# A change to a kernel

A Trainium2 kernel in raw Bass for eight cores. Each change is traced through the code before it is run; then its result is given, and at the end why.

## The inputs

From the reference program:

~~~python
kernel_name = 'mk_recurrent_d1_jaxref_1024_e2ddec'
def setup_inputs(seed: int = 0):
    np.random.seed(seed)
    _w = jnp.asarray
    def _L0_attn_setup():
        import jax, jax.numpy as jnp
        import numpy as np
        D_MODEL = 1024
        N_HEAD = 16
        HEAD_DIM = D_MODEL // N_HEAD
        def _split_heads(x):
            B, L, D = x.shape
            return x.reshape(B, L, N_HEAD, HEAD_DIM).transpose(0, 2, 1, 3)
        key = jax.random.key(seed)
        ks = jax.random.split(key, 11)
        B, L = (1, 2048)
        s = 1.0 / np.sqrt(D_MODEL)
        return {'q': jax.random.normal(ks[0], (B, L, D_MODEL), jnp.float32), 'k': jax.random.normal(ks[1], (B, L, D_MODEL), jnp.float32), 'v': jax.random.normal(ks[2], (B, L, D_MODEL), jnp.float32), 'w_q': jax.random.normal(ks[3], (D_MODEL, D_MODEL), jnp.float32) * s, 'b_q': jax.random.normal(ks[4], (D_MODEL,), jnp.float32) * s, 'w_k': jax.random.normal(ks[5], (D_MODEL, D_MODEL), jnp.float32) * s, 'b_k': jax.random.normal(ks[6], (D_MODEL,), jnp.float32) * s, 'w_v': jax.random.normal(ks[7], (D_MODEL, D_MODEL), jnp.float32) * s, 'b_v': jax.random.normal(ks[8], (D_MODEL,), jnp.float32) * s, 'w_o': jax.random.normal(ks[9], (D_MODEL, D_MODEL), jnp.float32) * s, 'b_o': jax.random.normal(ks[10], (D_MODEL,), jnp.float32) * s}
    _L0_attn_in = _L0_attn_setup()
    def _L0_ffn_setup():
        import jax, jax.numpy as jnp
        import numpy as np
        TOP_K = 8
        CAPACITY = 512
        def _silu(x):
            return x * jax.nn.sigmoid(x)
        key = jax.random.key(seed)
        ks = jax.random.split(key, 7)
        B, S, H, E, I, Is = (2, 1024, 1024, 64, 512, 2048)
        s = 0.05
        return {'hidden_states': jax.random.normal(ks[0], (B, S, H), jnp.float32), 'gate_w': jax.random.normal(ks[1], (H, E), jnp.float32) * s, 'shared_gate_w': jax.random.normal(ks[2], (H, 1), jnp.float32) * s, 'shared_gate_up_w': jax.random.normal(ks[3], (H, 2 * Is), jnp.float32) * s, 'shared_down_w': jax.random.normal(ks[4], (Is, H), jnp.float32) * s, 'expert_gate_up_w': jax.random.normal(ks[5], (E, H, 2 * I), jnp.float32) * s, 'expert_down_w': jax.random.normal(ks[6], (E, I, H), jnp.float32) * s}
    _L0_ffn_in = _L0_ffn_setup()
    _d = {
        "L0_attn_q": _L0_attn_in["q"],
        "L0_attn_k": _L0_attn_in["k"],
        "L0_attn_v": _L0_attn_in["v"],
        "L0_attn_w_q": _L0_attn_in["w_q"],
        "L0_attn_b_q": _L0_attn_in["b_q"],
        "L0_attn_w_k": _L0_attn_in["w_k"],
        "L0_attn_b_k": _L0_attn_in["b_k"],
        "L0_attn_w_v": _L0_attn_in["w_v"],
        "L0_attn_b_v": _L0_attn_in["b_v"],
        "L0_attn_w_o": _L0_attn_in["w_o"],
        "L0_attn_b_o": _L0_attn_in["b_o"],
        "L0_ffn_gate_w": _L0_ffn_in["gate_w"],
        "L0_ffn_shared_gate_w": _L0_ffn_in["shared_gate_w"],
        "L0_ffn_shared_gate_up_w": _L0_ffn_in["shared_gate_up_w"],
        "L0_ffn_shared_down_w": _L0_ffn_in["shared_down_w"],
        "L0_ffn_expert_gate_up_w": _L0_ffn_in["expert_gate_up_w"],
        "L0_ffn_expert_down_w": _L0_ffn_in["expert_down_w"],
    }
    _x0 = _d["L0_attn_q"]
    _d["L0_attn_q"] = jax.random.normal(jax.random.fold_in(jax.random.key(seed), 1), (8, 4096, 1024), dtype=_x0.dtype)
    del _x0
    return _d
~~~

## The kernel

This version passes the check below. Parts that the changes do not touch are left out, as marked.

~~~python
import numpy as np
import ml_dtypes
import concourse.bass as bass
import concourse.mybir as mybir
from concourse.bass import IndirectOffsetOnAxis
from concourse.bass_utils import run_bass_kernel_spmd
F32 = mybir.dt.float32
BF16 = mybir.dt.bfloat16
I32 = mybir.dt.int32
ALU = mybir.AluOpType
AF = mybir.ActivationFunctionType
AXX = mybir.AxisListType.X
D = 1024
T = 32768
TC = 4096
NT = 32
GT = 256
NB = 8
KVL = 2048
NH = 16
# ... lines 21 to 27 stand in the diff
SCRATCH = 16384
EARLY = 12
XW = D // 2 + E
NPB = 6
class Steps:
# ... lines 33 to 37 left out
    def done(self, ins, sem=None):
        sem = self.own if sem is None else sem
        self.counted[sem] = self.counted.get(sem, 0) + 1
        ins.then_inc(sem, 1)
        self.last = (sem, self.counted[sem])
        return self.last
    def settle(self, step=None):
        step = self.last if step is None else step
        if step is not None:
            self.eng.wait_ge(step[0], step[1])
def build_nc():
# ... lines 49 to 60 left out
    d_bv = nc.dram_tensor("b_v", [1, D], F32, kind="ExternalInput").ap()
    d_bo = nc.dram_tensor("b_o", [1, D], F32, kind="ExternalInput").ap()
    d_gw = nc.dram_tensor("gate_w", [D, E], F32, kind="ExternalInput").ap()
    d_sgw = nc.dram_tensor("sgw", [D, 1], F32, kind="ExternalInput").ap()
    d_sguw = nc.dram_tensor("sguw", [D, 4096], F32, kind="ExternalInput").ap()
    d_sdw = nc.dram_tensor("sdw", [2048, D], F32, kind="ExternalInput").ap()
    d_egu = nc.dram_tensor("egu", [E, D, D], F32, kind="ExternalInput").ap()
    d_edw = nc.dram_tensor("edw", [E, 512, D], F32, kind="ExternalInput").ap()
    d_cm = nc.dram_tensor("cmask", [128, 8], F32, kind="ExternalInput").ap()
    d_am = nc.dram_tensor("amat", [128, 1024], F32, kind="ExternalInput").ap()
    d_out = nc.dram_tensor("out", [TC, D], F32, kind="ExternalOutput").ap()
    d_xn = nc.dram_tensor("xn_scr", [TC + 128, XW], F32, kind="Internal").ap()
    d_xnfm = nc.dram_tensor("xnfm_scr", [D, TC], BF16, kind="Internal").ap()
# ... lines 74 to 80 stand in the diff
    c_id_b = nc.inline_tensor(np.eye(128).astype(ml_dtypes.bfloat16), name="c_id_b")
    c_one_b = nc.inline_tensor(np.ones((128, 128)).astype(ml_dtypes.bfloat16), name="c_one_b")
    c_mean = nc.inline_tensor(np.full((128, 128), 1.0 / D, np.float32), name="c_mean")
    c_tok = nc.inline_tensor((PAY - np.arange(TC)).astype(np.float32).reshape(NT, 128).T.copy(),
                             name="c_tok")
    c_dum = nc.inline_tensor(np.stack([TC + np.arange(128), PAY - TC - np.arange(128)],
                                      axis=1).astype(np.float32), name="c_dum")
# ... lines 88 to 90 left out
        def al(self, name, shape, dtype, align=64):
            itm = {F32: 4, BF16: 2, I32: 4}[dtype]
            per_part = int(np.prod(shape[1:])) * itm
            off = (self.cur + align - 1) // align * align
            self.cur = off + per_part
            return nc.alloc_sbuf_tensor_at(name, list(shape), dtype, offset=off)
    BASE = (nc.sbuf_base + 63) // 64 * 64
    TOP = nc.sbuf_top
    P = Alloc(BASE)
    s_id_f = P.al("s_id_f", [128, 128], F32)
    s_id_b = P.al("s_id_b", [128, 128], BF16)
    s_one_b = P.al("s_one_b", [128, 128], BF16)
# ... lines 103 to 111 left out
    s_dum = P.al("s_dum", [128, 2], F32)
    s_cst = P.al("s_cst", [128, 8], F32)
    s_tokid = P.al("s_tokid", [128, E], I32)
# ... lines 115 to 124 left out
    L_vm = a.al("L_vm", [64, TC], F32)
    s_vm = a.al("s_vm", [64, EARLY // 2 * 128], F32)
    L_a16 = a.al("L_a16", [64, 128], F32)
    L_vld = a.al("L_vld", [128, E], F32)
    L_val = a.al("L_val", [128, E], F32)
    L_tok = a.al("L_tok", [128, E], F32)
# ... lines 131 to 147 left out
    R_o8 = [a.al(f"R_o8{i}", [128, K8], F32) for i in range(2)]
# ... lines 149 to 157 left out
    R_W = [a.al(f"R_W{i}", [128, E], F32) for i in range(2)]
    R_v2 = [a.al(f"R_v2{i}", [128, E], F32) for i in range(2)]
# ... lines 160 to 166 stand in the diff
    A_base = a.cur
    A_w = [a.al(f"A_w{i}", [128, 8 * D], BF16) for i in range(2)]
# ... lines 169 to 173 left out
    A_brep = a.al("A_brep", [128, D], F32)
# ... lines 175 to 190 stand in the diff
    a = Alloc(G_base)
# ... lines 192 to 234 left out
    pbC = nc.alloc_psum_tensor("pbC", [128, 512], F32)
    pbD = nc.alloc_psum_tensor("pbD", [128, 512], F32)
    pbE = nc.alloc_psum_tensor("pbE", [128, 512], F32)
    pbF = nc.alloc_psum_tensor("pbF", [128, 512], F32)
    pb = [pbA[:, 0:512], pbA[:, 512:1024], pbB[:, 0:512], pbB[:, 512:1024],
          pbC[:], pbD[:]]
# ... lines 241 to 246 left out
    def sem(name):
        if name not in named:
            named[name] = spare.pop() if spare else nc.alloc_semaphore(name)
        return named[name]
# ... lines 251 to 268 left out
    with nc.Block() as block:
        @block.sync
        def _(sp):
# ... lines 272 to 274 left out
            sp.dma_start(out=s_id_f[:], in_=c_id_f.ap()).then_inc(cst_ld, 16)
            sp.dma_start(out=s_id_b[:], in_=c_id_b.ap()).then_inc(cst_ld, 16)
            sp.dma_start(out=s_one_b[:], in_=c_one_b.ap()).then_inc(cst_ld, 16)
            sp.dma_start(out=s_tok[:], in_=c_tok.ap()).then_inc(cst_ld, 16)
            sp.dma_start(out=s_dum[:], in_=c_dum.ap()).then_inc(cst_ld, 16)
# ... lines 280 to 328 left out
    def stage_route(tag, b_lo, b_hi, tiles, vm):
# ... lines 330 to 358 left out
        with nc.Block() as block:
# ... lines 360 to 406 left out
            def _(pe):
                for s in range(last + 1):
# ... lines 409 to 448 left out
                    if s >= 4 and s % 2 == 0 and (s - 4) // 2 < ng:
# ... lines 450 to 453 left out
                        pe.transpose(pb[3][0:64, 0:128], R_v2[g % 2][:], s_id_f[:]).then_inc(v2_tp, 1)
            @block.scalar
            def _(act):
                for s in range(last + 1):
# ... lines 458 to 463 left out
                    if s < tiles:
# ... lines 465 to 470 left out
                        act.activation(out=s_rstd[:, s:s + 1], in_=R_lnt[s % 2][:], func=AF.Exp,
                                       scale=-0.5).then_inc(rstd, 1)
                    if 1 <= s <= tiles:
# ... lines 474 to 478 left out
                        act.copy(out=R_fm[t % 3][:], in_=pbh[t % 2][0:128, 0:1024]).then_inc(fm_cp, 1)
                    if s >= 3 and s % 2 == 1 and (s - 3) // 2 < ng:
# ... lines 481 to 485 left out
                        act.activation(out=R_ex[g % 2][:], in_=R_uo[g % 2][:], func=AF.Exp,
                                       bias=R_nmx[g % 2][:], scale=s_rstd[:, j:j + 1]).then_inc(ex, 1)
# ... lines 488 to 499 left out
            def _(vector):
                dv = Steps(vector, dv_own)
                for s in range(last + 1):
# ... lines 503 to 546 left out
                    if route and o % 2 == 1:
# ... lines 548 to 558 left out
                        dv.done(vector.tensor_reduce(out=R_uo[q][:],
                                                     in_=R_sel8[:].rearrange("p (r e) -> p e r", r=8),
                                                     axis=AXX, op=ALU.add))
# ... lines 562 to 572 left out
                    if s >= 3 and s % 2 == 1 and (s - 3) // 2 < ng:
# ... lines 574 to 588 left out
                        st_exm = dv.done(vector.scalar_tensor_tensor(
                            out=R_exm[q][:], in0=R_ex[q][:], scalar=1.0, in1=R_Mo[q][:],
                            op0=ALU.mult, op1=ALU.mult, accum_out=R_sum[q][:]))
                        dv.settle(st_sel)
                        if g >= 2:
                            vector.wait_ge(v2_tp, g - 1)
                        dv.done(vector.tensor_scalar(out=R_v2[q][:], in0=R_sel[q][:],
                                                     scalar1=s_tok[:, j:j + 1], scalar2=None,
                                                     op0=ALU.mult), v2_dv)
                        dv.settle(st_exm)
                        dv.done(vector.reciprocal(out=R_inv[q][:], in_=R_sum[q][:]))
                        dv.settle()
                        if g >= 2:
                            vector.wait_ge(w_st[q], 16 * (g // 2))
                        dv.done(vector.scalar_tensor_tensor(
# ... lines 604 to 610 stand in the diff
        rem_dv = sem(tag + "_rem_dv")
        rem_pe = sem(tag + "_rem_pe")
        vm_st = sem(tag + "_vm_st")
        with nc.Block() as block:
            if first:
                @block.sync
                def _(sp):
                    sp.wait_ge(rem_dv, 1)
                    sp.dma_start(out=d_vm, in_=vm).then_inc(vm_st, 16)
                    sp.wait_ge(vm_st, 16)
# ... lines 621 to 627 stand in the diff
                              L_one[:], start=True, stop=True).then_inc(rem_pe, 1)
# ... lines 629 to 638 stand in the diff
                if first:
                    dv.settle()
                    dv.done(vector.memset(L_one[:], 1.0))
                    dv.done(vector.tensor_reduce(out=L_rem[:], in_=vm, axis=AXX, op=ALU.max))
                    dv.settle()
# ... lines 644 to 657 stand in the diff
                    dv.settle()
                    dv.done(vector.tensor_scalar(out=L_min[:], in0=L_min[:], scalar1=CAP - 0.5,
                                                 scalar2=None, op0=ALU.is_lt))
                    dv.settle()
                    vector.wait_ge(rem_pe, 1)
                    dv.done(vector.tensor_tensor(out=s_flag[:], in0=pb[5][0:1, 0:1], in1=L_min[:],
                                                 op=ALU.add))
                dv.settle()
    egu_rows = d_egu.rearrange("e d n -> (e d) n")
    edw_rows = d_edw.rearrange("e d n -> (e d) n")
    def stage_experts(tag):
# ... lines 669 to 681 left out
        with nc.Block() as block:
            @block.gpsimd
            def _(pool):
                pool.wait_ge(y_zeroed, 16 * (TC // 128 + 1))
                for e in range(E + 3):
                    if e < E:
# ... lines 688 to 691 left out
                        pool.indirect_dma_start(
                            out=C_eb[p][:], out_offset=None, in_=d_xn[:, :],
                            in_offset=IndirectOffsetOnAxis(ap=s_tokid[:, e:e + 1], axis=0)).then_inc(gather[p], 16)
# ... lines 695 to 704 left out
                    if e >= 3:
# ... lines 706 to 709 left out
                        pool.indirect_dma_start(
                            out=d_yacc[:, :],
                            out_offset=IndirectOffsetOnAxis(ap=s_tokid[:, o:o + 1], axis=0),
                            in_=C_ebo[o % 2][:], in_offset=None, compute_op=ALU.add).then_inc(sc[o % 2], 16)
# ... lines 714 to 767 left out
            def _(act):
                for e in range(E):
# ... lines 770 to 772 left out
                    act.copy(out=C_ebt[e % 2][:], in_=pbh[0][0:128, 0:1024]).then_inc(tp_cp, 1)
# ... lines 774 to 778 left out
            def _(vector):
                for e in range(E + 2):
                    if e >= 2:
# ... lines 782 to 787 left out
                        vector.tensor_scalar(out=C_ebo[o % 2][:, 0:512], in0=pb[2][0:128, 0:512],
                                             scalar1=w, scalar2=None, op0=ALU.mult)
                        vector.tensor_scalar(out=C_ebo[o % 2][:, 512:1024], in0=pb[3][0:128, 0:512],
                                             scalar1=w, scalar2=None, op0=ALU.mult).then_inc(out_dv, 1)
# ... lines 792 to 797 left out
                    if e < E:
                        vector.wait_ge(si, e + 1)
                        if e >= 2:
                            vector.wait_ge(at_pe, e - 1)
# ... lines 802 to 808 stand in the diff
    x_gu_ld = [sem(f"x_gu_ld{i}") for i in range(2)]
# ... lines 810 to 817 stand in the diff
                       .rearrange("(p a) n -> p a n", p=128)).then_inc(x_gu_ld[e % 2], 16)
# ... lines 819 to 822 left out
    NP = NH // 2
# ... lines 824 to 830 stand in the diff
    kvq_pe = sem("kvq_pe")
    k_dv = sem("kvq_k_dv")
    v_dv = sem("kvq_v_dv")
    v_act = sem("kvq_v_act")
    q_dv = sem("kvq_q_dv")
    q_st = [sem(f"kvq_q_st{i}") for i in range(4)]
    ones_pool = sem("kvq_ones")
    with nc.Block() as block:
        @block.gpsimd
        def _(pool):
            def weights(dst, src, done):
# ... lines 842 to 856 left out
                expert_rows(pool, e)
# ... lines 858 to 864 stand in the diff
            for n in range(8, 16):
                sp.wait_ge(kvq_pe, 8 * (n - 4))
# ... lines 867 to 882 left out
        def _(pe):
            for n in range(16):
# ... lines 885 to 890 left out
                for g in range(8):
                    m = n * 8 + g
                    if m >= 4:
# ... lines 894 to 896 left out
                        elif o < 64:
                            if o % 2:
                                pe.wait_ge(v_dv, (o - 31) // 2)
                            else:
                                pe.wait_ge(v_act, (o - 30) // 2)
                        else:
                            pe.wait_ge(q_dv, o - 63)
                    bank = pb[m % 4]
                    for i in range(8):
                        if n < 4 or n >= 8:
                            mm = pe.matmul(bank[0:128, 0:512], A_w[0][:, i * D + g * 128:i * D + (g + 1) * 128],
                                           src[:, i * 512:(i + 1) * 512], start=(i == 0), stop=(i == 7))
                        else:
                            mm = pe.matmul(bank[0:128, 0:512],
# ... lines 911 to 914 left out
        @block.scalar
# ... lines 916 to 923 stand in the diff
            for m in range(128):
                if m < 32 or m >= 64 or m % 2:
                    vector.wait_ge(kvq_pe, m + 1)
                if m < 32:
                    sl, oc = m // 8, m % 8
                    vector.tensor_scalar(out=A_kh[oc][:, sl * 512:(sl + 1) * 512], in0=pb[m % 4][0:128, 0:512],
                                         scalar1=s_bk[:, oc:oc + 1], scalar2=None, op0=ALU.add).then_inc(k_dv, 1)
# ... lines 931 to 938 stand in the diff
                        vector.wait_ge(q_st[q % 4], 16 * (q // 4))
                    vector.tensor_scalar(out=A_qo[q % 4][:], in0=pb[m % 4][0:128, 0:512],
                                         scalar1=s_bq[:, q % 8:q % 8 + 1], scalar2=None, op0=ALU.add).then_inc(q_dv, 1)
            vector.wait_ge(k_dv, 32)
            vector.wait_ge(v_dv, 16)
    NS = NB * NP
    av_at = [[] for _ in range(16 * NS + 16)]
    av_index = {}
    for n in range(NS):
# ... lines 948 to 959 left out
    ex_act = sem("at_ex_act")
# ... lines 961 to 970 stand in the diff
    s_st = [sem("at_s_st0"), sem("at_s_st1")]
    x_tp = sem("x_tp")
    x_ebt = sem("x_ebt")
    x_gate = sem("x_gate")
    x_up = sem("x_up")
    x_th = sem("x_th")
    x_t1 = sem("x_t1")
    x_act = sem("x_act")
    x_at = sem("x_at")
    x_actT = sem("x_actT")
    x_dn = sem("x_dn")
    x_out = sem("x_out")
    x_add = [sem("x_add0"), sem("x_add1")]
    x_own = sem("x_own")
    fil = [pbE[:], pbF[:]]
    OP0 = 9
    LAST = NS + OP0
    with nc.Block() as block:
        @block.gpsimd
        def _(pool):
            pool.dma_start(out=A_wo[:].rearrange("p (c n) -> p c n", c=8),
                           in_=d_wo.rearrange("(c p) n -> p c n", p=128)).then_inc(wo_ld, 16)
            for e in range(E):
# ... lines 994 to 998 left out
                pool.wait_ge(x_out, 2 * (e + 1))
                if e + 3 < E:
                    expert_rows(pool, e + 3)
                if e:
# ... lines 1003 to 1010 stand in the diff
            for i in range(2):
                pool.wait_ge(x_gu_ld[i], 16 * (E // 2))
                pool.wait_ge(x_dw_ld[i], 16 * (E // 2))
                pool.wait_ge(x_add[i], 16 * (E // 2))
        @block.sync
        def _(sp):
            sp.dma_start(out=A_brep[:], in_=d_bo.broadcast_to([128, D])).then_inc(bo_ld, 16)
            for n in range(2):
                sp.dma_start(out=A_q[n][:], in_=d_qs[n * 128:(n + 1) * 128, :]).then_inc(at_q_ld[n], 16)
            for n in range(LAST + 1):
                if n + 2 < NS:
# ... lines 1022 to 1025 left out
                if n > OP0:
                    m = n - 1 - OP0
                    j, ns = m // 2, m % 2
                    sp.wait_ge(op_dv, m + 1)
                    sp.dma_start(out=d_s[j * 128:(j + 1) * 128, ns * 512:(ns + 1) * 512],
# ... lines 1031 to 1054 stand in the diff
                act.wait_ge(sc_pe, g + 1)
                if g >= NPB:
                    act.wait_ge(av_pe, av_index[((g - NPB) // 16, (g - NPB) % 16)] + 1)
                act.activation(out=A_P[g % NPB][:], in_=(pbA if g % 2 == 0 else pbB)[:, 0:1024], func=AF.Exp,
                               scale=0.125).then_inc(ex_act, 1)
                if g % 16 == 3:
                    e = g // 16
# ... lines 1062 to 1068 stand in the diff
                n, k = g // 16, g % 16
                if k == 0:
# ... lines 1071 to 1074 left out
                hp = n % NP
                pe.matmul(st[:, 0:512], A_kh[hp][0:64, k * 128:(k + 1) * 128], A_q[n % 3][0:64, :],
                          start=True, stop=True)
                pe.matmul(st[:, 512:1024], A_kh[hp][64:128, k * 128:(k + 1) * 128], A_q[n % 3][64:128, :],
                          start=True, stop=True).then_inc(sc_pe, 1)
            def values(n, k):
                g = 16 * n + k
# ... lines 1082 to 1093 stand in the diff
                m = e - 1 - OP0
                if e:
                    pe.wait_ge(x_t1, e)
                if m >= 0:
                    pe.wait_ge(op_dv, m + 1)
# ... lines 1099 to 1107 stand in the diff
                    pe.wait_ge(x_ebt, e + 1)
                    pe.wait_ge(x_gu_ld[e % 2], 16 * (e // 2 + 1))
# ... lines 1110 to 1116 stand in the diff
            def up(e, i0, i1):
# ... lines 1118 to 1124 stand in the diff
            def act_transposed(e):
# ... lines 1126 to 1132 stand in the diff
                    if ns == 0:
                        pe.wait_ge(x_actT, e + 1)
                        pe.wait_ge(x_dw_ld[e % 2], 16 * (e // 2 + 1))
                    elif e + 1 < E:
                        pe.wait_ge(x_ebt, e + 2)
# ... lines 1138 to 1144 stand in the diff
                    mm.then_inc(x_dn, 1)
            def project(n, i0, i1):
                m = n - OP0
# ... lines 1148 to 1154 stand in the diff
                        pe.wait_ge(x_out, 2 * E)
                    else:
                        pe.wait_ge(op_dv, max(m - 1, 1))
                for i in range(i0, i1):
                    mm = pe.matmul(fil[n % 2], A_ot[b % 2][:, i * 512 + tt * 128:i * 512 + (tt + 1) * 128],
# ... lines 1160 to 1163 left out
            def bias_row(n):
                ns = n - 2
                pe.wait_ge(x_t1, n + 1)
# ... lines 1167 to 1198 left out
        def _(vector):
            dv = Steps(vector, x_own)
# ... lines 1201 to 1223 stand in the diff
                vector.wait_ge(op_pe, m + 1)
                if j:
                    vector.wait_ge(s_st[ns], 16 * j)
                dv.done(vector.tensor_tensor(out=A_s[ns][:], in0=fil[n % 2],
                                             in1=A_brep[:, ns * 512:(ns + 1) * 512], op=ALU.add), op_dv)
            def weigh(e, ns):
                vector.wait_ge(x_dn, 2 * e + ns + 1)
# ... lines 1231 to 1243 stand in the diff
            for n in range(LAST):
                if 1 <= n <= NS:
                    release(n - 1)
                if n < E:
# ... lines 1248 to 1263 stand in the diff
                    ns = n - 2
                    vector.wait_ge(brep_pe, ns + 1)
                    vector.wait_ge(bo_ld, 16)
                    dv.done(vector.tensor_tensor(out=A_brep[:, ns * 512:(ns + 1) * 512], in0=fil[n % 2],
                                                 in1=A_brep[:, ns * 512:(ns + 1) * 512], op=ALU.add), brep_dv)
                if n < E:
# ... lines 1270 to 1280 stand in the diff
            dv.settle()
# ... lines 1282 to 1285 left out
    with nc.Block() as block:
        @block.sync
        def _(sp):
            sp.dma_start(out=A_chk[:], in_=d_den).then_inc(chk_ld, 16)
# ... lines 1290 to 1307 left out
    with nc.If(bad > 0):
        borrow_from(["kvq", "x"])
        with nc.Fori(0, NB) as blk:
# ... lines 1311 to 1325 left out
            with nc.Block() as block:
# ... lines 1327 to 1337 left out
                def _(pe):
                    pe.wait_ge(gd_q, 16)
                    for tt in range(4):
                        for h in range(NH):
# ... lines 1342 to 1351 left out
                            for c in range(2):
                                if 2 * n + c >= 2:
                                    pe.wait_ge(gd_tc, 2 * n + c - 1)
                                for k in range(8):
                                    mm = pe.transpose(pbh[c][0:128, k * 128:(k + 1) * 128],
                                                      G_P[:, (c * 8 + k) * 128:(c * 8 + k + 1) * 128], s_id_b[:])
                                mm.then_inc(gd_tp, 1)
                            pe.wait_ge(gd_tc, 2 * (n + 1))
                            if n:
# ... lines 1361 to 1367 stand in the diff
                        pe.wait_ge(gd_tc, 2 * NH * (tt + 1))
                        for i in range(8):
                            mm = pe.transpose(pbh[0][0:128, i * 128:(i + 1) * 128],
                                              G_o[:, i * 128:(i + 1) * 128], s_id_b[:])
# ... lines 1372 to 1393 left out
                def _(vector):
                    dv = Steps(vector, gd_own)
                    for tt in range(4):
                        for h in range(NH):
# ... lines 1398 to 1400 left out
                            for c in range(4):
                                dv.done(vector.tensor_reduce(out=G_m4[:, c:c + 1], in_=pb[c][0:128, 0:512],
                                                             axis=AXX, op=ALU.max))
# ... lines 1404 to 1444 left out
    with nc.If(left > 0):
# ... lines 1446 to 1448 left out
        with nc.Block() as block:
            @block.sync
            def _(sp):
                sp.dma_start(out=L_vm[:, 0:EARLY // 2 * 128], in_=d_vm).then_inc(left_dv, 16)
# ... lines 1453 to 1460 stand in the diff
    wg_ld = sem("wg_ld")
# ... lines 1462 to 1473 left out
    with nc.Block() as block:
        @block.gpsimd
        def _(pool):
# ... lines 1477 to 1480 left out
            for j in range(NT):
# ... lines 1482 to 1485 left out
                pool.tensor_tensor(out=B_out[p][:], in0=B_ffn[p][:], in1=B_x[p][:],
                                   op=ALU.add).then_inc(s_out, 1)
        @block.sync
        def _(sp):
# ... lines 1490 to 1494 left out
            for j in range(NT):
                p = j % 2
                rows = slice(j * 128, (j + 1) * 128)
                if j >= 2:
                    sp.wait_ge(s_out, j - 1)
                sp.dma_start(out=B_x[p][:], in_=d_x_own[rows, :]).then_inc(row_ld[p], 16)
                sp.dma_start(out=B_s[p][:], in_=d_s[rows, :]).then_inc(row_ld[p], 16)
                sp.dma_start(out=B_y[p][:], in_=d_yacc[rows, :]).then_inc(row_ld[p], 16)
# ... lines 1503 to 1566 left out
        def _(vector):
            for b in range(NB):
                for jj in range(16):
# ... lines 1570 to 1573 left out
                    vector.tensor_tensor(out=B_act[jj][:], in0=B_sh[n % 2][:],
                                         in1=pb[(jj % 2) * 2 + 1][0:128, 0:512], op=ALU.mult).then_inc(s_act, 1)
                for tt in range(4):
# ... lines 1577 to 1579 left out
                    for ns in range(2):
                        vector.wait_ge(s_dn, 2 * j + ns + 1)
                        vector.scalar_tensor_tensor(
                            out=B_y[p][:, ns * 512:(ns + 1) * 512], in0=pb[4 + ns][0:128, 0:512],
                            scalar=s_sgt[:, j:j + 1], in1=B_y[p][:, ns * 512:(ns + 1) * 512],
                            op0=ALU.mult, op1=ALU.add).then_inc(s_ffn, 1)
                    vector.wait_ge(s_gg, j + 1)
                    vector.tensor_tensor(out=B_ffn[p][:], in0=B_ffn[p][:], in1=B_s[p][:],
                                         op=ALU.mult).then_inc(s_mul, 1)
# ... lines 1589 to 1634 left out
~~~

## The check

Each version is built for the chip and then run in the instruction-level simulator with its race detector on. The run must end, and the outputs must be finite and agree with the reference within bounds. A version can fail by a data race, a semaphore race, a deadlock, NaN or inf, wrong values, a read of memory that it has not written, or a refusal by the build. The simulator fills memory that was never written with NaN and refuses most reads of bytes that still belong to an earlier tile.

## Change 1, to the kernel above

~~~diff
--- before.py
+++ after.py
@@ -21,7 +21,7 @@
 E = 64
 K8 = 8
 CAP = 512
-LCAP = 128
+LCAP = 96
 NCORE = 8
 EPS = 1e-5
 PAY = 65536.0
@@ -74,7 +74,6 @@
     d_yacc = nc.dram_tensor("yacc_scr", [TC + 128, D], F32, kind="Internal").ap()
     d_s = nc.dram_tensor("s_scr", [TC, D], F32, kind="Internal").ap()
     d_den = nc.dram_tensor("den_scr", [2 * NB * 8, 512], F32, kind="Internal").ap()
-    d_rec = nc.dram_tensor("rec_scr", [2 * NB * 8, 512], F32, kind="Internal").ap()
     d_vm = nc.dram_tensor("vm_scr", [64, EARLY // 2 * 128], F32, kind="Internal").ap()
     d_qs = nc.dram_tensor("q_scr", [NB * 1024, 512], BF16, kind="Internal").ap()
     c_id_f = nc.inline_tensor(np.eye(128, dtype=np.float32), name="c_id_f")
@@ -160,7 +159,7 @@
     R_top = a.cur
     a = Alloc(ARENA0)
     A_kh = [a.al(f"A_kh{i}", [128, KVL], BF16) for i in range(8)]
-    A_vh = a.al("A_vh", [128, 16 * NH * 65], BF16)
+    A_vh = a.al("A_vh", [128, 16 * NH // 2 * 192], BF16)
     A_wgu = [a.al(f"A_wgu{p}", [128, 8 * D], BF16) for p in range(2)]
     A_wd = [a.al(f"A_wd{p}", [128, 4 * D], BF16) for p in range(2)]
     A_eb = [a.al(f"A_eb{p}", [128, XW], F32) for p in range(3)]
@@ -175,16 +174,16 @@
     G_base = a.cur
     A_q = [a.al(f"A_q{i}", [128, 512], BF16) for i in range(3)]
     A_P = [a.al(f"A_P{i}", [128, 1024], BF16) for i in range(NPB)]
-    A_un = [a.al(f"A_un{i}", [65, 512], F32) for i in range(2)]
-    A_den = a.al("A_den", [128, 8], F32)
-    A_rec = a.al("A_rec", [64, 1024], F32)
+    A_un = a.al("A_un", [128, 512], F32)
+    A_den = a.al("A_den", [128, 512], F32)
+    A_rec = a.al("A_rec", [128, 512], F32)
     A_ot = [a.al(f"A_ot{i}", [128, 8 * 512], BF16) for i in range(2)]
     A_s = [a.al(f"A_s{i}", [128, 512], F32) for i in range(2)]
-    A_ebt = a.al("A_ebt", [128, D], BF16)
+    A_ebt = a.al("A_ebt", [128, 8 * LCAP], BF16)
     A_th = a.al("A_th", [128, 512], F32)
     A_t1 = a.al("A_t1", [128, 512], F32)
     A_act = a.al("A_act", [128, 512], BF16)
-    A_actT = a.al("A_actT", [128, 512], BF16)
+    A_actT = a.al("A_actT", [128, 4 * LCAP], BF16)
     A_ebo = [a.al(f"A_ebo{p}", [128, D], F32) for p in range(2)]
     A_bvr = a.al("A_bvr", [128, 8 * 128], BF16)
     A3_top = a.cur
@@ -604,7 +603,7 @@
                             out=R_W[q][:], in0=R_exm[q][:], scalar=R_inv[q][:], in1=R_sel[q][:],
                             op0=ALU.mult, op1=ALU.mult), w_dv)
                 dv.settle()
-    def stage_lists(tag, vm, first):
+    def stage_lists(tag, vm, n, first):
         round_dv = sem(tag + "_round_dv")
         lists = sem(tag + "_lists")
         ids_pe = sem(tag + "_ids_pe")
@@ -621,7 +620,7 @@
             @block.tensor
             def _(pe):
                 pe.wait_ge(lists, 1)
-                pe.transpose(pb[4][0:128, 0:64], L_a16[:], s_id_f[0:64, 0:64]).then_inc(ids_pe, 1)
+                pe.transpose(pb[4][0:n, 0:64], L_a16[:, 0:n], s_id_f[0:64, 0:64]).then_inc(ids_pe, 1)
                 if first:
                     pe.wait_ge(rem_dv, 1)
                     pe.matmul(pb[5][0:1, 0:1], L_rem[:],
@@ -629,10 +628,10 @@
             @block.vector
             def _(vector):
                 dv = Steps(vector, round_dv)
-                for rd in range(LCAP // K8):
+                for rd in range(n // K8):
                     dv.settle()
                     dv.done(vector.max(out=L_a16[:, rd * 8:(rd + 1) * 8], in_=vm),
-                            lists if rd == LCAP // K8 - 1 else None)
+                            lists if rd == n // K8 - 1 else None)
                     dv.settle()
                     dv.done(vector.match_replace(out=vm, in_to_replace=L_a16[:, rd * 8:(rd + 1) * 8],
                                                  in_values=vm, imm_value=0.0))
@@ -644,14 +643,14 @@
                     dv.done(vector.tensor_scalar(out=L_rem[:], in0=L_rem[:], scalar1=0.5, scalar2=None,
                                                  op0=ALU.is_gt), rem_dv)
                 vector.wait_ge(ids_pe, 1)
-                dv.done(vector.tensor_scalar(out=L_vld[:], in0=pb[4][0:128, 0:64], scalar1=0.5,
+                dv.done(vector.tensor_scalar(out=L_vld[0:n, :], in0=pb[4][0:n, 0:64], scalar1=0.5,
                                              scalar2=None, op0=ALU.is_gt))
-                dv.done(vector.tensor_scalar(out=L_val[:], in0=pb[4][0:128, 0:64], scalar1=-1.0,
-                                             scalar2=s_dum[:, 1:2], op0=ALU.mult, op1=ALU.add))
+                dv.done(vector.tensor_scalar(out=L_val[0:n, :], in0=pb[4][0:n, 0:64], scalar1=-1.0,
+                                             scalar2=s_dum[0:n, 1:2], op0=ALU.mult, op1=ALU.add))
                 dv.settle()
-                dv.done(vector.tensor_tensor(out=L_tok[:], in0=L_val[:], in1=L_vld[:], op=ALU.mult))
+                dv.done(vector.tensor_tensor(out=L_tok[0:n, :], in0=L_val[0:n, :], in1=L_vld[0:n, :], op=ALU.mult))
                 dv.settle()
-                dv.done(vector.tensor_scalar(out=s_tokid[:], in0=L_tok[:], scalar1=s_dum[:, 0:1],
+                dv.done(vector.tensor_scalar(out=s_tokid[0:n, :], in0=L_tok[0:n, :], scalar1=s_dum[0:n, 0:1],
                                              scalar2=None, op0=ALU.add))
                 if first:
                     dv.done(vector.tensor_reduce(out=L_min[:], in_=s_T[0:1, :], axis=AXX, op=ALU.min))
@@ -802,7 +801,7 @@
                         vector.tensor_tensor(out=C_act[e % 2][:], in0=C_sh[e % 2][:],
                                              in1=pb[1][0:128, 0:512], op=ALU.mult).then_inc(act_dv, 1)
     stage_route("route", 0, EARLY, NT, s_vm)
-    stage_lists("list", s_vm[:], True)
+    stage_lists("list", s_vm[:], LCAP, True)
     egu_rows = d_egu.rearrange("e d n -> (e d) n")
     edw_rows = d_edw.rearrange("e d n -> (e d) n")
     x_rows = [sem(f"x_rows{i}") for i in range(3)]
@@ -810,8 +809,8 @@
     x_dw_ld = [sem(f"x_dw_ld{i}") for i in range(2)]
     def expert_rows(pool, e):
         pool.indirect_dma_start(
-            out=A_eb[e % 3][:], out_offset=None, in_=d_xn[:, :],
-            in_offset=IndirectOffsetOnAxis(ap=s_tokid[:, e:e + 1], axis=0)).then_inc(x_rows[e % 3], 16)
+            out=A_eb[e % 3][0:LCAP, :], out_offset=None, in_=d_xn[:, :],
+            in_offset=IndirectOffsetOnAxis(ap=s_tokid[0:LCAP, e:e + 1], axis=0)).then_inc(x_rows[e % 3], 16)
     def expert_gate_up(pool, e):
         pool.dma_start(out=A_wgu[e % 2][:].rearrange("p (a n) -> p a n", a=8),
                        in_=egu_rows[e * D:(e + 1) * D, :]
@@ -824,7 +823,8 @@
     kfm3 = d_kfm.rearrange("(p c) t -> p c t", p=128)
     vfm3 = d_vfm.rearrange("(p c) t -> p c t", p=128)
     xnfm3 = d_xnfm.rearrange("(c p) t -> p c t", p=128)
-    vh4 = A_vh[:].rearrange("p (k h c) -> p k h c", k=16, c=65)
+    vh5 = A_vh[:].rearrange("p (k h t d) -> p k h t d", k=16, h=8, t=3)
+    vhp = A_vh[:].rearrange("p (k h c) -> p k h c", k=16, h=8)
     w_ld = [sem("kvq_wk_ld"), sem("kvq_wv_ld"), sem("kvq_wq_ld")]
     src_ld = [sem(f"kvq_src_ld{i}") for i in range(5)]
     x_src_ld = [sem(f"kvq_x_src_ld{i}") for i in range(5)]
@@ -858,7 +858,7 @@
             for e in range(2):
                 expert_gate_up(pool, e)
                 expert_down(pool, e)
-            pool.memset(vh4[:, :, :, 64:65], 1.0).then_inc(ones_pool, 1)
+            pool.memset(vh5[:, :, :, 1, :], 1.0).then_inc(ones_pool, 1)
             pool.wait_ge(ones_pool, 1)
         @block.sync
         def _(sp):
@@ -916,8 +916,8 @@
         def _(act):
             for m in range(32, 64, 2):
                 act.wait_ge(kvq_pe, m + 1)
-                act.copy(out=vh4[:, (m - 32) // 2, 0:8, 0:64],
-                         in_=pb[m % 4][0:128, 0:512].rearrange("p (h d) -> p h d", h=8)).then_inc(v_act, 1)
+                act.copy(out=vh5[:, (m - 32) // 2, 0:4, 0:3:2, :],
+                         in_=pb[m % 4][0:128, 0:512].rearrange("p (h t d) -> p h t d", h=4, t=2)).then_inc(v_act, 1)
             act.wait_ge(v_act, 16)
         @block.vector
         def _(vector):
@@ -931,8 +931,8 @@
                 elif m < 64:
                     if m % 2 == 0:
                         continue
-                    vector.tensor_copy(out=vh4[:, (m - 32) // 2, 8:16, 0:64],
-                                       in_=pb[m % 4][0:128, 0:512].rearrange("p (h d) -> p h d", h=8)).then_inc(v_dv, 1)
+                    vector.tensor_copy(out=vh5[:, (m - 32) // 2, 4:8, 0:3:2, :],
+                                       in_=pb[m % 4][0:128, 0:512].rearrange("p (h t d) -> p h t d", h=4, t=2)).then_inc(v_dv, 1)
                 else:
                     q = m - 64
                     if q >= 4:
@@ -961,10 +961,7 @@
     av_pe = sem("at_av_pe")
     un_dv = sem("at_un_dv")
     den_st = sem("at_den_st")
-    den_ld = sem("at_den_ld")
     rec_dv = sem("at_rec_dv")
-    rec_st = sem("at_rec_st")
-    rec_ld = sem("at_rec_ld")
     ot_dv = sem("at_ot_dv")
     op_pe = sem("at_op_pe")
     op_dv = sem("at_op_dv")
@@ -1003,8 +1000,8 @@
                     pool.wait_ge(x_add[(e - 1) % 2], 16 * ((e - 1) // 2 + 1))
                 pool.indirect_dma_start(
                     out=d_yacc[:, :],
-                    out_offset=IndirectOffsetOnAxis(ap=s_tokid[:, e:e + 1], axis=0),
-                    in_=A_ebo[e % 2][:], in_offset=None, compute_op=ALU.add).then_inc(x_add[e % 2], 16)
+                    out_offset=IndirectOffsetOnAxis(ap=s_tokid[0:LCAP, e:e + 1], axis=0),
+                    in_=A_ebo[e % 2][0:LCAP, :], in_offset=None, compute_op=ALU.add).then_inc(x_add[e % 2], 16)
             pool.wait_ge(wo_ld, 16)
             for i in range(3):
                 pool.wait_ge(x_rows[i], 16 * len(range(i, E, 3)))
@@ -1031,24 +1028,14 @@
                                  in_=A_s[ns][:]).then_inc(s_st[ns], 16)
                 if 1 <= n <= NS:
                     o = n - 1
-                    sp.wait_ge(un_dv, 2 * (o + 1))
+                    sp.wait_ge(un_dv, 4 * (o + 1))
                     for i in range(2):
                         sp.dma_start(out=d_den[2 * o + i:2 * o + i + 1, :],
-                                     in_=A_un[i][64:65, :]).then_inc(den_st, 16)
-                    sp.wait_ge(den_st, 32 * (o + 1))
-                    sp.dma_start(out=A_den[:], in_=d_den[2 * o:2 * o + 2, :]
-                                 .rearrange("r (a c) -> (r a) c", c=8)).then_inc(den_ld, 16)
-                    sp.wait_ge(rec_dv, o + 1)
-                    sp.dma_start(out=d_rec[2 * o:2 * o + 2, :].rearrange("r (a c) -> (r a) c", c=8),
-                                 in_=A_den[:]).then_inc(rec_st, 16)
-                    sp.wait_ge(rec_st, 16 * (o + 1))
-                    if o:
-                        sp.wait_ge(ot_dv, 2 * o)
-                    sp.dma_start(out=A_rec[:], in_=d_rec[2 * o:2 * o + 2, :]
-                                 .rearrange("(o r) q -> o (r q)", o=1).broadcast_to([64, 1024])).then_inc(rec_ld, 16)
+                                     in_=A_den[64 * i:64 * i + 1, :]).then_inc(den_st, 16)
             m = LAST - OP0
             for i in range(2):
                 sp.wait_ge(s_st[i], 16 * NT)
+            sp.wait_ge(den_st, 32 * NS)
         @block.scalar
         def _(act):
             for g in range(16 * NS):
@@ -1062,7 +1049,7 @@
                     act.wait_ge(x_gate, e + 1)
                     if e:
                         act.wait_ge(x_t1, e)
-                    act.activation(out=A_th[:], in_=fil[e % 2], func=AF.Tanh, scale=0.5).then_inc(x_th, 1)
+                    act.activation(out=A_th[0:LCAP, :], in_=fil[e % 2][0:LCAP, :], func=AF.Tanh, scale=0.5).then_inc(x_th, 1)
         @block.tensor
         def _(pe):
             def scores(g):
@@ -1082,12 +1069,12 @@
                 hp = n % NP
                 pe.wait_ge(ex_act, g + 1)
                 if k == 0 and n:
-                    pe.wait_ge(un_dv, 2 * n - 1)
-                pe.matmul(pbC[0:65, :], vh4[:, k, 2 * hp, :], A_P[g % NPB][:, 0:512],
+                    pe.wait_ge(un_dv, 4 * n - 2)
+                pe.matmul(pbC[:], vhp[:, k, hp, 0:128], A_P[g % NPB][:, 0:512],
                           start=(k == 0), stop=(k == 15))
                 if k == 0 and n:
-                    pe.wait_ge(un_dv, 2 * n)
-                pe.matmul(pbD[0:65, :], vh4[:, k, 2 * hp + 1, :], A_P[g % NPB][:, 512:1024],
+                    pe.wait_ge(un_dv, 4 * n)
+                pe.matmul(pbD[:], vhp[:, k, hp, 64:192], A_P[g % NPB][:, 512:1024],
                           start=(k == 0), stop=(k == 15)).then_inc(av_pe, 1)
             def rows_transposed(e):
                 pe.wait_ge(x_rows[e % 3], 16 * (e // 3 + 1))
@@ -1099,9 +1086,9 @@
                 if 2 <= e - 1 <= 3:
                     pe.wait_ge(brep_dv, e - 2)
                 bank = fil[(e - 1) % 2].bitcast(BF16)
-                rows = A_eb[e % 3][:, 0:D // 2].bitcast(BF16)
+                rows = A_eb[e % 3][0:LCAP, 0:D // 2].bitcast(BF16)
                 for i in range(8):
-                    mm = pe.transpose(bank[:, i * 128:(i + 1) * 128], rows[:, i:D:8], s_id_b[:])
+                    mm = pe.transpose(bank[:, i * LCAP:(i + 1) * LCAP], rows[:, i:D:8], s_id_b[0:LCAP, 0:LCAP])
                 mm.then_inc(x_tp, 1)
             def gate(e, i0, i1):
                 if i0 == 0:
@@ -1110,7 +1097,7 @@
                     if e:
                         pe.wait_ge(x_out, 2 * e - 1)
                 for i in range(i0, i1):
-                    mm = pe.matmul(fil[e % 2], A_ebt[:, i * 128:(i + 1) * 128],
+                    mm = pe.matmul(fil[e % 2][0:LCAP, :], A_ebt[:, i * LCAP:(i + 1) * LCAP],
                                    A_wgu[e % 2][:, i * D:i * D + 512], start=(i == 0), stop=(i == 7))
                 if i1 == 8:
                     mm.then_inc(x_gate, 1)
@@ -1118,7 +1105,7 @@
                 if i0 == 0 and e:
                     pe.wait_ge(x_out, 2 * e)
                 for i in range(i0, i1):
-                    mm = pe.matmul(fil[1 - e % 2], A_ebt[:, i * 128:(i + 1) * 128],
+                    mm = pe.matmul(fil[1 - e % 2][0:LCAP, :], A_ebt[:, i * LCAP:(i + 1) * LCAP],
                                    A_wgu[e % 2][:, i * D + 512:(i + 1) * D], start=(i == 0), stop=(i == 7))
                 if i1 == 8:
                     mm.then_inc(x_up, 1)
@@ -1126,7 +1113,8 @@
                 pe.wait_ge(x_act, e + 1)
                 bank = fil[1 - e % 2].bitcast(BF16)
                 for i in range(4):
-                    mm = pe.transpose(bank[:, i * 128:(i + 1) * 128], A_act[:, i:512:4], s_id_b[:])
+                    mm = pe.transpose(bank[:, i * LCAP:(i + 1) * LCAP], A_act[0:LCAP, i:512:4],
+                                      s_id_b[0:LCAP, 0:LCAP])
                 mm.then_inc(x_at, 1)
             def down(e, ns, i0, i1):
                 if i0 == 0:
@@ -1138,7 +1126,7 @@
                     else:
                         pe.wait_ge(op_dv, e - OP0 + 1)
                 for i in range(i0, i1):
-                    mm = pe.matmul(fil[(1 - e % 2) if ns == 0 else e % 2], A_actT[:, i * 128:(i + 1) * 128],
+                    mm = pe.matmul(fil[(1 - e % 2) if ns == 0 else e % 2][0:LCAP, :], A_actT[:, i * LCAP:(i + 1) * LCAP],
                                    A_wd[e % 2][:, i * D + ns * 512:i * D + (ns + 1) * 512],
                                    start=(i == 0), stop=(i == 3))
                 if i1 == 4:
@@ -1148,7 +1136,7 @@
                 b, tt, ns = m // 8, (m // 2) % 4, m % 2
                 if i0 == 0:
                     if m % 8 == 0:
-                        pe.wait_ge(ot_dv, 2 * NP * (b + 1))
+                        pe.wait_ge(ot_dv, NP * (b + 1))
                     if n < E:
                         pe.wait_ge(x_t1, n + 1)
                     elif n == E:
@@ -1201,23 +1189,22 @@
             def release(n):
                 vector.wait_ge(av_pe, av_index[(n, 15)] + 1)
                 if n:
-                    vector.wait_ge(ot_dv, 2 * n)
+                    vector.wait_ge(ot_dv, n)
                     vector.wait_ge(den_st, 32 * n)
-                dv.done(vector.tensor_copy(out=A_un[0][:], in_=pbC[0:65, :]), un_dv)
-                dv.done(vector.tensor_copy(out=A_un[1][:], in_=pbD[0:65, :]), un_dv)
+                dv.done(vector.tensor_copy(out=A_den[0:64, :], in_=pbC[64:128, :]), un_dv)
+                dv.done(vector.tensor_copy(out=A_un[0:64, :], in_=pbC[0:64, :]), un_dv)
+                dv.done(vector.tensor_copy(out=A_den[64:128, :], in_=pbD[0:64, :]), un_dv)
+                dv.done(vector.tensor_copy(out=A_un[64:128, :], in_=pbD[64:128, :]), un_dv)
             def inverse(n):
-                vector.wait_ge(den_ld, 16 * (n + 1))
-                dv.done(vector.reciprocal(out=A_den[:], in_=A_den[:]), rec_dv)
+                vector.wait_ge(un_dv, 4 * (n + 1))
+                dv.done(vector.reciprocal(out=A_rec[:], in_=A_den[:]), rec_dv)
             def normalise(n):
                 b, hp = n // NP, n % NP
-                vector.wait_ge(rec_ld, 16 * (n + 1))
+                vector.wait_ge(rec_dv, n + 1)
                 if hp == 0 and b >= 2:
                     vector.wait_ge(op_pe, 8 * (b - 1))
-                ot = A_ot[b % 2][:, hp * 512:(hp + 1) * 512]
-                dv.done(vector.tensor_tensor(out=ot[0:64, :], in0=A_un[0][0:64, :], in1=A_rec[:, 0:512],
-                                             op=ALU.mult), ot_dv)
-                dv.done(vector.tensor_tensor(out=ot[64:128, :], in0=A_un[1][0:64, :], in1=A_rec[:, 512:1024],
-                                             op=ALU.mult), ot_dv)
+                dv.done(vector.tensor_tensor(out=A_ot[b % 2][:, hp * 512:(hp + 1) * 512], in0=A_un[:],
+                                             in1=A_rec[:], op=ALU.mult), ot_dv)
             def shift(n):
                 m = n - OP0
                 j, ns = m // 2, m % 2
@@ -1231,13 +1218,14 @@
                 if ns == 0 and e >= 2:
                     vector.wait_ge(x_add[e % 2], 16 * (e // 2))
                 dv.done(vector.tensor_scalar(
-                    out=A_ebo[e % 2][:, ns * 512:(ns + 1) * 512], in0=fil[(1 - e % 2) if ns == 0 else e % 2],
-                    scalar1=A_eb[e % 3][:, D // 2 + e:D // 2 + e + 1], scalar2=None, op0=ALU.mult), x_out)
+                    out=A_ebo[e % 2][0:LCAP, ns * 512:(ns + 1) * 512],
+                    in0=fil[(1 - e % 2) if ns == 0 else e % 2][0:LCAP, :],
+                    scalar1=A_eb[e % 3][0:LCAP, D // 2 + e:D // 2 + e + 1], scalar2=None, op0=ALU.mult), x_out)
             def rows_out(e):
                 vector.wait_ge(x_tp, e + 1)
                 if e:
                     vector.wait_ge(x_up, e)
-                dv.done(vector.tensor_copy(out=A_ebt[:], in_=fil[(e - 1) % 2].bitcast(BF16)), x_ebt)
+                dv.done(vector.tensor_copy(out=A_ebt[:], in_=fil[(e - 1) % 2].bitcast(BF16)[:, 0:8 * LCAP]), x_ebt)
             dv.done(vector.tensor_copy(out=A_bvr[:].rearrange("p (c m) -> p c m", c=8),
                                        in_=s_bvt[:].unsqueeze(2).to_broadcast([128, 8, 128])), bv_dv)
             rows_out(0)
@@ -1248,16 +1236,21 @@
                     vector.wait_ge(x_th, n + 1)
                     if n:
                         dv.settle()
-                    dv.done(vector.scalar_tensor_tensor(out=A_t1[:], in0=A_th[:], scalar=1.0, in1=fil[n % 2],
+                    dv.done(vector.scalar_tensor_tensor(out=A_t1[0:LCAP, :], in0=A_th[0:LCAP, :], scalar=1.0,
+                                                        in1=fil[n % 2][0:LCAP, :],
                                                         op0=ALU.add, op1=ALU.mult), x_t1)
+                if 1 <= n <= NS:
+                    inverse(n - 1)
+                if n < E:
                     vector.wait_ge(x_up, n + 1)
                     if n:
                         vector.wait_ge(x_at, n)
-                    dv.settle()
-                    dv.done(vector.scalar_tensor_tensor(out=A_act[:], in0=A_t1[:], scalar=0.5,
-                                                        in1=fil[1 - n % 2], op0=ALU.mult, op1=ALU.mult), x_act)
+                    vector.wait_ge(x_t1, n + 1)
+                    dv.done(vector.scalar_tensor_tensor(out=A_act[0:LCAP, :], in0=A_t1[0:LCAP, :], scalar=0.5,
+                                                        in1=fil[1 - n % 2][0:LCAP, :], op0=ALU.mult,
+                                                        op1=ALU.mult), x_act)
                 if 1 <= n <= NS:
-                    inverse(n - 1)
+                    normalise(n - 1)
                 if n >= OP0:
                     shift(n)
                 if 2 <= n <= 3:
@@ -1270,11 +1263,9 @@
                     vector.wait_ge(x_at, n + 1)
                     if n:
                         vector.wait_ge(x_dn, 2 * n)
-                    dv.done(vector.tensor_copy(out=A_actT[:], in_=fil[1 - n % 2].bitcast(BF16)[:, 0:512]), x_actT)
+                    dv.done(vector.tensor_copy(out=A_actT[:], in_=fil[1 - n % 2].bitcast(BF16)[:, 0:4 * LCAP]), x_actT)
                     if n + 1 < E:
                         rows_out(n + 1)
-                if 1 <= n <= NS:
-                    normalise(n - 1)
                 if n < E:
                     weigh(n, 0)
                     weigh(n, 1)
@@ -1361,7 +1352,7 @@
                                 pe.wait_ge(gd_o, n)
                             for k in range(16):
                                 mm = pe.matmul(pb[4][0:128, 0:64], G_PT[:, k * 128:(k + 1) * 128],
-                                               vh4[:, k, h, 0:64],
+                                               vh5[:, k, h // 2, h % 2 * 2, :],
                                                start=(k == 0), stop=(k == 15))
                             mm.then_inc(gd_av, 1)
                         pe.wait_ge(gd_o, (tt + 1) * NH)
@@ -1453,8 +1444,8 @@
                 sp.wait_ge(left_dv, 16)
         stage_route("route", EARLY, GT // 4, 0, L_vm)
         clear_stage(["list"])
-        with nc.Fori(0, CAP // LCAP - 1):
-            stage_lists("list", L_vm[:], False)
+        with nc.Fori(0, (CAP - LCAP + 127) // 128):
+            stage_lists("list", L_vm[:], 128, False)
             stage_experts("expert")
             clear_stage(["list", "expert"])
     spare.clear()
~~~

### Trace

1. The hunks in order.
 - `LCAP` 128 → 96.
 - `d_rec` is removed.
 - `A_vh` goes from 16·NH·65 to 16·NH//2·192 bf16 elements.
 - `A_un`, `A_den` and `A_rec` become one [128,512] F32 tile each. `A_ebt` is 8·LCAP wide and `A_actT` is 4·LCAP wide.
 - `stage_lists` takes `n`. Its rounds, transpose, `L_*` and `s_tokid` rows use `0:n`.
 - `expert_rows` and the scatter use 96 rows.
 - `vh5`/`vhp` replace `vh4`, touching the ones memset, the ScalarE and VectorE copies, and the fallback read.
 - Semaphores `den_ld`, `rec_st` and `rec_ld` go, and `un_dv` counts 4 per step.
 - SP stores rows 0 and 64 of `A_den`, with a final `den_st` wait.
 - Value matmuls fill all of pbC/pbD.
 - Expert matmuls, transposes and vector ops use 96 rows.
 - `release`, `inverse` and `normalise` are rewritten, and the last two move earlier.
 - The leftover loop has (CAP−LCAP+127)//128 trips of n = 128.

2. Lists. n = 96 gives 12 rounds, rd 0..11, filling `L_a16[:, 0:96]`. `lists` fires at rd = 11. The transpose reads [64,96] into `pb[4][0:96, 0:64]`, with a 64×64 identity. `s_tokid[0:96]` is written, and the gather and scatter read only `s_tokid[0:LCAP, ...]`. The leftover path runs (416+127)//128 = 4 trips of 128, so 512 ≥ 416 entries, and `n` = 128 rewrites all rows before `stage_experts`. Entries beyond 96 stay positive in `vm`, `L_rem` sees them, and `vm` is saved by `sp.dma_start(out=d_vm, in_=vm)`. The lists lose nothing.

3. V layout. Per k there are 8 pairs × 3 × 64 = 1536 elements. Slot 1 of each pair gets 1.0 from Pool; slots 0 and 2 come from `0:3:2`. ScalarE fills pairs 0..3 (heads 0..7) and VectorE fills pairs 4..7. `vhp[..., 0:128]` is [v0 | ones], so pbC rows 0..63 hold values and 64..127 hold the sum. `64:192` is [ones | v1], so pbD rows 0..63 hold the sum and 64..127 the values. The fallback index `h % 2 * 2` picks slot 0 or 2. The mapping agrees; each output is 512 fp32, one bank.

4. Release counts. Step n = 0 makes `un_dv` 4: after two copies pbC is free, after four pbD is. For n = 1, PE waits 4·1−2 = 2 before pbC and 4 before pbD. For n = 63 it waits 250 and 252. Each copy has one PSUM input and keeps spans of 64 partitions starting at 0 or 64. SP waits `4 * (o + 1)` before storing `A_den` rows 0 and 64; the next `release` waits `den_st` 32·n. The closing wait is 32·64 = 2048 for 128 stores of 16.

5. Does `inverse` overwrite `A_rec` too early? `release(n)` waits `ot_dv` ≥ n before new copies, and `inverse(n)` follows it on the same engine, so the earlier multiply is complete. `inverse` waits `un_dv` 4(n+1) and `normalise` waits `rec_dv` n+1. The projection wait becomes NP·(b+1) = 8 for b = 0, with one increment per step. `A_den` is now only read by the reciprocal, so it does not clash with SP's store.

6. Does the moved `inverse` break the `A_act` dependency? The old `dv.settle()` would name the newest step, from n = 1 on the reciprocal and not t1; `vector.wait_ge(x_t1, n + 1)` replaces it. That semaphore has one increment per expert. No cycle appears: `normalise(n-1)` waits only on `rec_dv` and `op_pe` 8(b−1), work of an earlier block.

7. Expert rows. The eight transposes of [96,128] yield 128 partitions × 96 columns, 768 bf16 = 1536 bytes of a 2 KiB bank. `rows_out` reads exactly `[:, 0:8 * LCAP]`. `A_actT` takes 384 columns from four transposes. Gate, up and down write 96 partitions, and tanh, t1, act and weigh read 96. The scatter source `A_ebo[...][0:LCAP, :]` is fully written by the two halves. No unwritten row is consumed.

8. Does the larger `A_vh` fit? The arena's printed part before `A_base`, in bytes per partition:
 - `A_kh` 8·2048·2 = 32768
 - `A_vh` 16·16//2·192·2 = 24576·2 = 49152 (was 33280)
 - `A_wgu` 2·8192·2 = 32768
 - `A_wd` 2·4096·2 = 16384
 - `A_eb` 3·576·4 = 6912

 This gives 137984.

9. From `G_base` on: `A_q` 3072, `A_P` 6·2048 = 12288, `A_un`+`A_den`+`A_rec` 6144, `A_ot` 16384, `A_s` 4096, `A_ebt` 1536, `A_th`+`A_t1` 4096, `A_act` 1024, `A_actT` 768, `A_ebo` 8192, `A_bvr` 2048. The sum is 59648. Between them stands `A_brep`, 4096. `A_wo` is declared in left-out lines, but the load views it with c = 8 and n = 1024 and it pairs with bf16 `A_ot`, so it holds at least 8·1024·2 = 16384.

10. Could `A_wo` hide under another buffer? It is loaded at the start of the attention block and read by `project` late, while `A_kh`, `A_vh`, `A_P`, `A_ot`, the expert weights and `A_eb` are in use. A correct layout needs it disjoint. The demand is 137984 + 16384 + 4096 + 59648 = 218112 bytes.

11. Against the limit: the Trainium skill's SBUF page gives 224 KiB active per partition less 16 KiB of DMA-descriptor scratch, about 208 KiB = 212992 bytes; the kernel names `SCRATCH = 16384` too. 218112 is 5120 bytes over, before the persistent tiles from `P` (`s_id_f` 512, `s_id_b` 256, `s_one_b` 256, `s_tokid` 256 and more), which add at least 1280. The overrun is at least 6400 bytes. The old sum was 218112 − 13024 = 205088, leaving 7904 for `P`, which agrees with the old version passing. The growth, +15872 for `A_vh` less 2848 elsewhere, is larger than that slack. How `TOP` is checked stands in left-out lines.

12. Weighing. Layout, counts and row limits of the rewritten dataflow hold in the printed code. Space does not: the attention arena with its persistents exceeds about 208 KiB whatever the schedule, and the build would meet that first. The uncertainty is the exact `nc.sbuf_top` and how `SCRATCH` is used, both unseen; a smaller reserve would let the version through. The forecast is a refusal for lack of SBUF.

Verdict before the run: the build refuses it (chance of passing: 37 in 100).

### Result

The version was refused by the build.

~~~text
AssertionError: SBUF tensor A_src4_151 at offset=226624 size=8192 overflows SBUF (234816 > 229376)
  line 1607, in kernel: _NC_CACHE = build_nc()
  line 168, in build_nc: A_src = [a.al(f"A_src{i}", [128, 8 * 512], BF16) for i in range(5)]
  line 95, in al: return nc.alloc_sbuf_tensor_at(name, list(shape), dtype, offset=off)
~~~

## Trying a fix

Steps 8 and 11 found this shortage. `A_src4_151` at 226624 plus 8192 gives 234816, 5440 past 229376; `A_vh` grew by 15872. A repair must shrink `A_vh`, which also relieves the attention arena. `s_one_b` already holds ones, so values need no copies beside them.

~~~diff
--- before.py
+++ after.py
@@ -160,5 +160,5 @@
     a = Alloc(ARENA0)
     A_kh = [a.al(f"A_kh{i}", [128, KVL], BF16) for i in range(8)]
-    A_vh = a.al("A_vh", [128, 16 * NH // 2 * 192], BF16)
+    A_vh = a.al("A_vh", [128, 16 * NH * 64], BF16)
     A_wgu = [a.al(f"A_wgu{p}", [128, 8 * D], BF16) for p in range(2)]
     A_wd = [a.al(f"A_wd{p}", [128, 4 * D], BF16) for p in range(2)]
@@ -824,6 +824,5 @@
     vfm3 = d_vfm.rearrange("(p c) t -> p c t", p=128)
     xnfm3 = d_xnfm.rearrange("(c p) t -> p c t", p=128)
-    vh5 = A_vh[:].rearrange("p (k h t d) -> p k h t d", k=16, h=8, t=3)
-    vhp = A_vh[:].rearrange("p (k h c) -> p k h c", k=16, h=8)
+    vh4 = A_vh[:].rearrange("p (k h d) -> p k h d", k=16, h=16)
     w_ld = [sem("kvq_wk_ld"), sem("kvq_wv_ld"), sem("kvq_wq_ld")]
     src_ld = [sem(f"kvq_src_ld{i}") for i in range(5)]
@@ -859,6 +858,4 @@
                 expert_gate_up(pool, e)
                 expert_down(pool, e)
-            pool.memset(vh5[:, :, :, 1, :], 1.0).then_inc(ones_pool, 1)
-            pool.wait_ge(ones_pool, 1)
         @block.sync
         def _(sp):
@@ -917,6 +914,6 @@
             for m in range(32, 64, 2):
                 act.wait_ge(kvq_pe, m + 1)
-                act.copy(out=vh5[:, (m - 32) // 2, 0:4, 0:3:2, :],
-                         in_=pb[m % 4][0:128, 0:512].rearrange("p (h t d) -> p h t d", h=4, t=2)).then_inc(v_act, 1)
+                act.copy(out=vh4[:, (m - 32) // 2, 0:8, :],
+                         in_=pb[m % 4][0:128, 0:512].rearrange("p (h d) -> p h d", h=8)).then_inc(v_act, 1)
             act.wait_ge(v_act, 16)
         @block.vector
@@ -932,6 +929,6 @@
                     if m % 2 == 0:
                         continue
-                    vector.tensor_copy(out=vh5[:, (m - 32) // 2, 4:8, 0:3:2, :],
-                                       in_=pb[m % 4][0:128, 0:512].rearrange("p (h t d) -> p h t d", h=4, t=2)).then_inc(v_dv, 1)
+                    vector.tensor_copy(out=vh4[:, (m - 32) // 2, 8:16, :],
+                                       in_=pb[m % 4][0:128, 0:512].rearrange("p (h d) -> p h d", h=8)).then_inc(v_dv, 1)
                 else:
                     q = m - 64
@@ -1071,9 +1068,13 @@
                 if k == 0 and n:
                     pe.wait_ge(un_dv, 4 * n - 2)
-                pe.matmul(pbC[:], vhp[:, k, hp, 0:128], A_P[g % NPB][:, 0:512],
+                pe.matmul(pbC[0:64, :], vh4[:, k, 2 * hp, :], A_P[g % NPB][:, 0:512],
+                          start=(k == 0), stop=(k == 15))
+                pe.matmul(pbC[64:128, :], s_one_b[:, 0:64], A_P[g % NPB][:, 0:512],
                           start=(k == 0), stop=(k == 15))
                 if k == 0 and n:
                     pe.wait_ge(un_dv, 4 * n)
-                pe.matmul(pbD[:], vhp[:, k, hp, 64:192], A_P[g % NPB][:, 512:1024],
+                pe.matmul(pbD[0:64, :], s_one_b[:, 0:64], A_P[g % NPB][:, 512:1024],
+                          start=(k == 0), stop=(k == 15))
+                pe.matmul(pbD[64:128, :], vh4[:, k, 2 * hp + 1, :], A_P[g % NPB][:, 512:1024],
                           start=(k == 0), stop=(k == 15)).then_inc(av_pe, 1)
             def rows_transposed(e):
@@ -1353,5 +1354,5 @@
                             for k in range(16):
                                 mm = pe.matmul(pb[4][0:128, 0:64], G_PT[:, k * 128:(k + 1) * 128],
-                                               vh5[:, k, h // 2, h % 2 * 2, :],
+                                               vh4[:, k, h, :],
                                                start=(k == 0), stop=(k == 15))
                             mm.then_inc(gd_av, 1)
~~~

`A_vh` falls from 49152 to 32768 bytes, so `A_src4` should end at 218432. The attention arena likely ends near 224832, below 229376. Each bank's two 64-row groups lie in different quadrants, so their `start` flags do not meet, and `av_pe` still follows the last matmul. The new risks are the output at partition 64, whose column tile must be derived from the slice, and a later fault in the rewritten rows that the refusal hid. Chance of passing: 72 in 100.

The patched version passed the check.

The run confirms that `A_vh` at 32768 bytes fits and that the output at partition 64 builds and agrees; the patched version was not run on a chip. The patch cures the fault. It gives up the joined value-and-sum matmul, so each head takes two, and leaves `ones_pool` unused. "Steps 8 and 11 found this shortage" is too strong: step 11 summed attention tiles, not `A_w` and `A_src`. "A repair must shrink `A_vh`" is too strong as well: the message asks for 5440 bytes anywhere below the end of `A_src4`. 224832 rests on left-out lines.

## Why change 1 failed

The tile named in the message belongs to the projection stage. Two `A_w` tiles (32768) and four `A_src` tiles lie below it, which puts `A_base` at 161088 and the arena's start at 23104. The 137984 bytes from `A_kh` to `A_eb` lie between those two.

The rule is the allocator's own assertion: offset plus size may not pass the top, 224 KiB, which the Trainium skill's SBUF page gives as active. Before the change each head stored 65 columns, one of them ones, so the same tiles ended at 218944. The third block of 64 per pair used up that room. In the patched version the bytes are no longer asked for.

On a chip. The build refuses this version, so no program exists and nothing reaches a chip.

The trace in hindsight. The forecast was right: the build refused for lack of SBUF. Steps 8 to 11 decided it, with `A_vh` at 49152 and a prefix of 137984.

Step 11 tested against "about 208 KiB = 212992 bytes"; the assertion compares absolute offsets with 229376. Its "218112 − 13024 = 205088" omits the padding of the old 32-byte `A_den` to 64: the sum is 205120, so the other buffers shrink by 2880, not 2848.

The trace never sized `A_w` and `A_src`, which meet the limit first; `A_src` stood in left-out lines. The place of `A_wo` in steps 9 and 10 also rested on those. If that layout is right, attention would have ended at 23104 + 218112 = 241216, also too high (likely, not run); in the patched version it ends at 224832. The result settles the doubt of step 12 about the top, not how `SCRATCH` is used: if its 16384 bytes lie within the 23104 below the arena, the test of step 11 and the assertion's agree.

To carry over. When a change widens a buffer low in an SBUF arena, add up every layout stacked above it, including tiles of other stages such as `A_w` and `A_src`, and compare the end offset with the allocator's limit.
